# A change to a kernel

A Trainium2 kernel in raw Bass. Each change is traced through the code before it is run; then its result is given, and at the end why.

## The inputs

From the reference program:

~~~python
kernel_name = 'mk_prb_d1_jaxref_r8_e1c778'
~~~

The reference program's inputs, by name, type and shape:

~~~text
L0_attn_x: float32 [1, 1024, 256]
L0_attn_Wq: float32 [256, 256]
L0_attn_Wk: float32 [256, 256]
L0_attn_Wv: float32 [256, 256]
L0_attn_Wg: float32 [256, 16]
L0_attn_bg: float32 [16]
L0_attn_Wo: float32 [256, 256]
L0_attn_bo: float32 [256]
L0_ffn_W_q: float32 [256, 128]
L0_ffn_keys: float32 [2, 64, 64]
L0_ffn_down_embed: float32 [512, 256]
L0_ffn_up_embed: float32 [512, 256]
L0_ffn_gate_w: float32 [256, 1024]
L0_ffn_up_w: float32 [256, 1024]
L0_ffn_down_w: float32 [1024, 256]
~~~

## The kernel

This version passes the check below. Parts that the changes do not touch are left out, as marked.

~~~python
from contextlib import ExitStack
import concourse.bass as bass
from concourse import mybir
F32 = mybir.dt.float32
F32R = mybir.dt.float32r
BF16 = mybir.dt.bfloat16
U32 = mybir.dt.uint32
ALU = mybir.AluOpType
ACT = mybir.ActivationFunctionType
AX = mybir.AxisListType
P = 128
N_TOK = 1024
HID = 256
KC = HID // P
NT = N_TOK // P
NG = NT
HEADS = 16
D = HID // HEADS
HG = 2
HPG = HEADS // HG
PAIRS = HEADS // 2
PW = 3 * D
TILE = 32
INTER = 1024
MC = INTER // P
NEXP = 512
EC = NEXP // P
NKEY = 64
TOPK = 8
NXI = NEXP // NKEY
EPS_DEN = 1e-6
EPS_LN = 1e-5
BETA_MIN, BETA_MAX = 0.8, 0.9995
MARK = -3.0e38
HALVES = 2
HT = N_TOK // HALVES
GPH = NG // HALVES
CPH = NT // HALVES
RANKED = 2
SPREAD = 32.0
HI, LO = 0, 1
PASSES = ((HI, HI), (HI, LO), (LO, HI))
FRONT = 4
START, PERIOD = 3, 7
def main_order():
    order = []
    for half in range(HALVES):
# ... lines 48 to 57 left out
def place_order(order):
    places = []
    for kind, i in order:
        if kind == "fin0":
            places += [("pT", i), ("fin", i)] if i % GPH == 0 else [("fin", i)]
        elif kind == "fin1":
            places += [("pT", i + 1)] if i % GPH < GPH - 1 else []
        elif kind != "fin2":
            places.append((kind, i))
    return places
ORDER = main_order()
PLACES = place_order(ORDER)
PLACE_OF = {what: n for n, what in enumerate(PLACES)}
CONST_PARTS = [("ident", P), ("xno", NXI * TOPK), ("chunkcol", NT), ("parity", 2), ("key32", NKEY), ("rank1", TOPK), ("causal", P),
               ("headblock", P), ("cos", NT * D), ("sin", NT * D), ("headrows", HG * P)]
def const_columns():
    at, out = 0, {}
    for name, n in CONST_PARTS:
        out[name] = (at, at + n)
        at += n
    return out, at
def build(nc, x, w_qk, w_vr, w_gu, w_de, w_down, w_ue, w_o, bg, bo, consts, out):
# ... lines 80 to 83 left out
    with ExitStack() as ctx:
        def sb(name, shape, dt=F32):
            return ctx.enter_context(nc.sbuf_tensor(name, shape, dt))
        def sem(name):
            return ctx.enter_context(nc.semaphore(name))
        bank = [ctx.enter_context(nc.psum_tensor(f"bank{i}", [P, 512], F32)) for i in range(8)]
# ... lines 90 to 96 left out
        yT = sb("yT", [P, HG, HT])
# ... lines 98 to 100 left out
        ROPES = 2
        ropeA = sb("ropeA", [P, ROPES, 2 * HID])
        def q_masked(c):
            return ring[:, c % 2, 0:2 * HG * P].rearrange("p (u o n) -> p u o n", u=HG, o=2)
        def q_plain(c):
            return ring[:, c % 2, 2 * HG * P:3 * HG * P].rearrange("p (u n) -> p u n", u=HG)
        def k_plain(c):
            return ring[:, c % 2, 3 * HG * P:4 * HG * P].rearrange("p (u n) -> p u n", u=HG)
        coef = sb("coef", [P, 2, EC, P])
# ... lines 110 to 113 left out
        state = sb("state", [P, HG, P])
# ... lines 115 to 119 left out
        WQK, WVG, WQR, KEYS = range(4)
        EARLY = ((KC, 2 * HID), (KC, HID + HEADS), (KC, P), (2, 2 * NKEY))
        N_EARLY = sum(k * n for k, n in EARLY)
        early = sb("early", [P, N_EARLY])
        early_p = sb("early_p", [P, 2, N_EARLY - 4 * NKEY], F32R)
        sc = early[:, 0:2048].rearrange("p (s b n) -> p s b n", s=2, b=2)
        def early_at(i):
            return sum(k * n for k, n in EARLY[:i])
        def early_w(i, part=None):
            k, n = EARLY[i]
            t = early if part is None else early_p[:, part]
            return t[:, early_at(i):early_at(i + 1)].rearrange("p (k n) -> p k n", k=k)
# ... lines 132 to 134 left out
        def stage(w):
            return (prob2[:, w] if w < 2 else mid2[:, w - 2]).rearrange("p (k n) -> p k n", k=KC)
        sil = sb("sil", [P, 2, HT])
        phi = sb("phi", [P, NT, 2 * HID])
# ... lines 139 to 167 left out
        upd = sb("upd", [P, HG, P])
        zt = sb("zt", [P, 2, HID])
# ... lines 170 to 173 left out
        enddec = sb("enddec", [P, HG, NT])
        den = sb("den", [P, HEADS])
        qscale = sb("qscale", [P, 2, HEADS])
        def con(name):
            a, b = cols[name]
            return cst[:, a:b] if b <= n_kept else recur[:, a - n_kept:b - n_kept]
        ident = con("ident")
        names = """x0_in x1_in x2_in x3_in ident_in rope_in kept_in headrows_in qk_in vr_in gu0_in gu1_in gu2_in gu3_in de_in down_in
            bg_in bo_in ue_in wo_in x_again0 x_again1 x_again2 x_again3 v_zero ones_ready stat_ready aggr_ready std_in
            std_ready rstd_ready xn_ready xnT_done xnT_hi xnT_lo qk_w_hi qk_w_lo vr_w_hi vr_w_lo gu_hi gu0_lo gu1_lo gu2_lo gu3_lo
            qr_done qrT_ready route_done route_ready z_ready zb_ready zexp_ready zden_ready zrec_ready beta_ready
            betaT_done decT_ready dec_done dec_ready rdec_ready endcol_ready enddec_done enddec_ready qk_done v_done v_ready
            ropeAB_ready rot_ready feat_in phi_ready kp_ready deT_hi deT_lo top_ready topi_ready xi_ready yi_ready pair_ready
            pair8_ready marked_ready chosen_ready pexp_ready tdif_ready etop_ready wdif_ready xw_exp yw_exp psel_ready rowcount_ready
            rowsum_ready total_ready rtotal_ready ymatch_ready yrank_ready xmatch_ready xmatchc_ready xcount_ready beyond_ready
            beyond1_ready xw_ready prob0_ready prob1_ready prob2_ready prob_ready zc_done zt_ready qz_ready densum_ready den_ready
            qscale_ready qs_ready tr_done k_ready qp_ready qm_ready s_done sc_ready u_done upd_ready state_ready y_done yT_ready
            gate_done up_done silu_ready mlp_ready h_done h_ready pT_done coef_ready fin_done xb_ready fin_ready
            out_done""".split()
        S = {n: sem(n) for n in names}
        block = ctx.enter_context(nc.Block())
        def group_cols(g, within=N_TOK):
            T, j = divmod(g % (2 * within // (2 * P)), 2)
            return slice(T * 2 * P + j, (T + 1) * 2 * P - 1 + j, 2)
        def steps(n):
            return [(c, n - START - PERIOD * c) for c in range(NT) if 0 <= n - START - PERIOD * c <= 8]
        def place(kind, i):
            return bank[PLACE_OF[kind, i] % 3]
        def wait_place_free(eng, kind, i):
            n = PLACE_OF[kind, i]
# ... lines 204 to 218 left out
            elif was == "pT":
                eng.wait_ge(S["coef_ready"], j + 1)
            else:
                eng.wait_ge(S["fin_ready"], j + 1)
        def gate_up(w, part):
            at = (w // 2) * 2 * HID
            return (gate_p, up_p)[w % 2][:, part, :, at:at + 2 * HID]
        def split_weights(eng, ops, w):
            eng.wait_ge(S["gu_hi"], w + 1)
            ops.tensor_tensor(gate_up(w, LO), stage(w), gate_up(w, HI).bitcast(F32), ALU.subtract).then_inc(S[f"gu{w}_lo"], 1)
        @block.sync
        def _(sp):
            def x_in(T):
                sp.dma_start(x_sb[:, 2 * T:2 * T + 2, :].rearrange("p j d -> p (j d)"), x_g[:, T, :]).then_inc(S[f"x{T}_in"], 16)
            def gate_up_in(w):
                sp.dma_start(stage(w), w_gu[:, w, :].rearrange("p (k n) -> p k n", k=KC)).then_inc(S[f"gu{w}_in"], 16)
# ... lines 235 to 252 left out
            for T in range(NG // 2):
                sp.wait_ge(S["u_done"], T + 1)
                sp.dma_start(phi[:, T, :], x_g[:, T, :]).then_inc(S[f"x_again{T}"], 16)
            for T in range(NG // 2):
                sp.wait_ge(S["fin_ready"], 2 * T + 2)
                sp.dma_start(out_g[:, T, :], phi[:, T, :]).then_inc(S["out_done"], 16)
            sp.wait_ge(S["out_done"], 16 * (NG // 2))
        @block.gpsimd
        def _(pool):
# ... lines 262 to 268 left out
            def weights_lo():
                pool.wait_ge(S["vr_w_hi"], 1)
                at = slice(early_at(WVG), early_at(KEYS))
                g.tensor_tensor(early_p[:, LO, at], early[:, at], early_p[:, HI, at].bitcast(F32), ALU.subtract).then_inc(S["vr_w_lo"], 1)
            def rotate(t):
                pool.wait_ge(S["ropeAB_ready"], 2 * t + 2)
                a, b = (z.rearrange("p (h s d) -> p h s d", s=2, d=D // 2) for z in (ropeA[:, t % ROPES], phi[:, t]))
                for s in range(2):
                    g.tensor_tensor(a[:, :, s, :], a[:, :, s, :], b[:, :, 1 - s, :], ALU.add).then_inc(S["rot_ready"], 1)
            def key_scale(t):
                pool.wait_ge(S["phi_ready"], t + 1)
                pool.wait_ge(S["rdec_ready"], 1)
                kk = phi[:, t, HID:2 * HID].rearrange("p (h d) -> p h d", d=D)
                g.tensor_tensor(kk, kk, rdec[:, t].unsqueeze(2).broadcast_to([P, HEADS, D]), ALU.mult).then_inc(S["kp_ready"], 1)
            def query_dot(c):
                pool.wait_ge(S["zt_ready"], c + 1)
                if c >= 1:
                    pool.wait_ge(S["densum_ready"], c)
                g.tensor_tensor(qz[:], phi[:, c, 0:HID], zt[:, c % 2], ALU.mult).then_inc(S["qz_ready"], 1)
            def query_scale(c):
                pool.wait_ge(S["qscale_ready"], c + 1)
                pool.wait_ge(S["qz_ready"], c + 1)
                qq = phi[:, c, 0:HID].rearrange("p (h d) -> p h d", d=D)
                g.tensor_tensor(qq, qq, qscale[:, c % 2].unsqueeze(2).broadcast_to([P, HEADS, D]), ALU.mult).then_inc(S["qs_ready"], 1)
            def pair_sums():
                for side in range(2):
                    pool.wait_ge(S["top_ready"], NG * side + NG)
                g.tensor_tensor(pair.rearrange("p g (a b) -> p g a b", b=TOPK),
                                top[:, 0].unsqueeze(3).broadcast_to([P, NG, TOPK, TOPK]),
                                top[:, 1].unsqueeze(2).broadcast_to([P, NG, TOPK, TOPK]), ALU.add).then_inc(S["pair_ready"], 1)
            def weight_exponents():
                for side in range(2):
                    pool.wait_ge(S["top_ready"], NG * side + NG)
                g.tensor_tensor(etop[:], top, top[:, :, :, 0:1].broadcast_to([P, 2, NG, TOPK]), ALU.subtract).then_inc(S["tdif_ready"], 1)
                g.tensor_tensor(xw[:], route[:, 0, :, 0:NXI], top[:, 0, :, 0:1].broadcast_to([P, NG, NXI]), ALU.subtract).then_inc(S["wdif_ready"], 1)
                g.tensor_tensor(yw[:], route[:, 1], top[:, 1, :, 0:1].broadcast_to([P, NG, NKEY]), ALU.subtract).then_inc(S["wdif_ready"], 1)
            def weigh_pairs():
                pool.wait_ge(S["etop_ready"], 1)
                pool.wait_ge(S["marked_ready"], NG)
                g.tensor_tensor(pair.rearrange("p g (a b) -> p g a b", b=TOPK),
                                etop[:, 0].unsqueeze(3).broadcast_to([P, NG, TOPK, TOPK]),
                                etop[:, 1].unsqueeze(2).broadcast_to([P, NG, TOPK, TOPK]), ALU.mult).then_inc(S["pexp_ready"], 1)
                pool.wait_ge(S["chosen_ready"], 1)
                pool.wait_ge(S["pexp_ready"], 1)
                g.tensor_tensor(pair, pair, chosen, ALU.mult).then_inc(S["psel_ready"], 1)
            def count_x():
                pool.wait_ge(S["xmatch_ready"], 1)
                pool.wait_ge(S["rowcount_ready"], 1)
                g.tensor_tensor(xmatch, xmatch, rowcount[:].unsqueeze(2).broadcast_to([P, NG, NXI, TOPK]), ALU.mult).then_inc(S["xmatchc_ready"], 1)
            def scale_xw():
                pool.wait_ge(S["xw_exp"], 1)
                pool.wait_ge(S["rtotal_ready"], 1)
                g.tensor_tensor(xw[:], xw[:], rtotal[:].unsqueeze(2).broadcast_to([P, NG, NXI]), ALU.mult).then_inc(S["xw_ready"], 1)
            def probabilities(q):
                b = q % GPH
                pool.wait_ge(S["prob0_ready"], q + 1)
                pool.wait_ge(S["yw_exp"], 1)
                g.tensor_tensor(prob[:, b], prob[:, b], yw[:, q].unsqueeze(1).broadcast_to([P, NXI, NKEY]), ALU.mult).then_inc(S["prob1_ready"], 1)
                pool.wait_ge(S["prob1_ready"], q + 1)
                pool.wait_ge(S["xw_ready"], 1)
                g.tensor_tensor(prob[:, b], prob[:, b], xw[:, q].unsqueeze(2).broadcast_to([P, NXI, NKEY]), ALU.mult).then_inc(S["prob2_ready"], 1)
                pool.wait_ge(S["prob2_ready"], q + 1)
                pool.wait_ge(S["beyond1_ready"], 2)
                g.tensor_tensor(prob[:, b, NXI - 1, NKEY - 1:NKEY], prob[:, b, NXI - 1, NKEY - 1:NKEY], beyond1[:, q:q + 1], ALU.add).then_inc(S["prob_ready"], 1)
            def add_bias(T):
                pool.wait_ge(S[f"x_again{T}"], 16)
                pool.wait_ge(S["bo_in"], 16)
                g.tensor_tensor(fin[:, 2 * T:2 * T + 2], fin[:, 2 * T:2 * T + 2], bo_sb[:].unsqueeze(1).broadcast_to([P, 2, HID]), ALU.add).then_inc(S["xb_ready"], 1)
# ... lines 337 to 347 left out
            for n, (kind, i) in enumerate(ORDER):
                for c, step in steps(n):
                    if step == 1:
                        query_dot(c)
                    if step == 2:
                        query_scale(c)
                    if step == 3 and 2 <= c + 1 < NT:
                        key_scale(c + 1)
                if kind == "qk":
# ... lines 357 to 370 left out
        def _(act):
            a = nc.scalar
            def root(T):
                act.wait_ge(S["std_in"], T + 1)
                a.activation(std[:, 2 * T:2 * T + 2], std[:, 2 * T:2 * T + 2], ACT.Sqrt).then_inc(S["std_ready"], 1)
            def early_hi(first, last, when, event):
                act.wait_ge(S[when], 16)
                at = slice(early_at(first), early_at(last))
                a.activation(early_p[:, HI, at], early[:, at], ACT.Copy).then_inc(S[event], 1)
            def xnT_hi(g):
                act.wait_ge(S["xnT_done"], g + 1)
                a.activation(xnT[:, HI, :, group_cols(g)], bank[g % 3][:, 0:2 * P].rearrange("p (k n) -> p k n", k=KC), ACT.Copy).then_inc(S["xnT_hi"], 1)
            def copy_queries(half):
                act.wait_ge(S["qr_done"], half + 1)
                a.activation(qrT[:, half * 512:half * 512 + 512], bank[half][:], ACT.Copy).then_inc(S["qrT_ready"], 1)
            def copy_route(half):
                act.wait_ge(S["route_done"], half + 1)
                a.activation(route[:, half].rearrange("p g n -> p (g n)"), bank[3 + half][:], ACT.Copy).then_inc(S["route_ready"], 1)
            def copy_v(t):
                act.wait_ge(S["v_done"], t + 1)
                b = bank[6 + t % 2]
                a.activation(vpad[:, t].rearrange("p r (s d) -> p r s d", d=D)[:, :, 0:3:2, :],
                             b[:, 0:HID].rearrange("p (r s d) -> p r s d", s=2, d=D), ACT.Copy).then_inc(S["v_ready"], 1)
                a.activation(beta[:, t * HEADS:(t + 1) * HEADS], b[:, HID:HID + HEADS], ACT.Copy).then_inc(S["z_ready"], 1)
            def weights_hi(w):
                act.wait_ge(S[f"gu{w}_in"], 16)
                a.activation(gate_up(w, HI), stage(w), ACT.Copy).then_inc(S["gu_hi"], 1)
            def deT_hi():
                act.wait_ge(S["de_in"], 16)
                a.activation(deT[:, HI], de_sb, ACT.Copy).then_inc(S["deT_hi"], 1)
            def features(t):
                act.wait_ge(S["rot_ready"], 2 * t + 2)
                a.activation(phi[:, t], ropeA[:, t % ROPES], ACT.Relu).then_inc(S["feat_in"], 1)
                a.activation(ropeA[:, t % ROPES], ropeA[:, t % ROPES], ACT.Exp).then_inc(S["feat_in"], 1)
            def silu(u):
                act.wait_ge(S["gate_done"], u + 1)
                if u >= 2:
                    act.wait_ge(S["mlp_ready"], u - 1)
                a.activation(sil[:, u % 2], place("gate", u)[:], ACT.Silu).then_inc(S["silu_ready"], 1)
            def copy_heads(c):
                act.wait_ge(S["tr_done"], c + 1)
                if c >= 2:
                    act.wait_ge(S["y_done"], c - 1)
                kq = bank[5][:].rearrange("p (w u n) -> p w u n", w=2, u=HG)
                a.activation(k_plain(c), kq[:, 1], ACT.Copy).then_inc(S["k_ready"], 1)
                for o in range(2):
                    a.activation(q_masked(c)[:, :, o, :], kq[:, 0], ACT.Copy, scale=con("parity")[:, o:o + 1]).then_inc(S["qm_ready"], 1)
                a.activation(q_plain(c), kq[:, 0], ACT.Copy).then_inc(S["qp_ready"], 1)
            def copy_y(c):
                act.wait_ge(S["y_done"], c + 1)
                if c >= CPH:
                    act.wait_ge(S["fin_done"], 2 * ((c - CPH) // 2) + 2)
                at = (c % CPH) * P
                a.activation(yT[:, :, at:at + P], bank[7][:, 0:HID].rearrange("p (u n) -> p u n", u=HG), ACT.Copy).then_inc(S["yT_ready"], 1)
            def expert_silu(v):
                act.wait_ge(S["h_done"], v + 1)
                if v == 0:
                    act.wait_ge(S["rowsum_ready"], 1)
                    act.wait_ge(S["xcount_ready"], 1)
                if v == EC:
                    act.wait_ge(S["coef_ready"], GPH)
                a.activation(hT[:, v % EC, :], place("h", v)[:], ACT.Silu).then_inc(S["h_ready"], 1)
            root(0)
            root(1)
            xnT_hi(0)
            xnT_hi(1)
            early_hi(WQK, WVG, "qk_in", "qk_w_hi")
            xnT_hi(2)
            xnT_hi(3)
            early_hi(WVG, KEYS, "vr_in", "vr_w_hi")
            root(2)
            root(3)
            xnT_hi(4)
            xnT_hi(5)
            weights_hi(0)
            xnT_hi(6)
            xnT_hi(7)
            weights_hi(1)
            features(0)
            act.wait_ge(S["v_zero"], 1)
            for t in range(4):
                copy_v(t)
            features(1)
            for t in range(4, NT):
                copy_v(t)
            weights_hi(2)
# ... lines 457 to 465 left out
            act.wait_ge(S["dec_done"], 1)
            a.activation(dec[:].rearrange("p t h -> p (t h)"), bank[5][:, 0:P], ACT.Copy).then_inc(S["dec_ready"], 1)
            act.wait_ge(S["tdif_ready"], 1)
            a.activation(etop[:], etop[:], ACT.Exp).then_inc(S["etop_ready"], 1)
# ... lines 470 to 472 left out
            for n, (kind, i) in enumerate(ORDER):
                if kind == "gate":
                    silu(i)
                if kind == "h":
                    expert_silu(i)
                for c, step in steps(n):
                    if step == 3:
                        copy_heads(c)
                    if step == 7:
                        copy_y(c)
                if n == 8:
# ... lines 484 to 487 left out
        def _(pe):
            t_ = nc.tensor
            def product(out_, pairs_):
                n = len(pairs_) * len(PASSES)
                i = 0
                for lhs, rhs in pairs_:
                    for a, b in PASSES:
                        mm = t_.matmul(out_, lhs(a), rhs(b), start=i == 0, stop=i == n - 1)
                        i += 1
                return mm
            def transpose_xn(g):
                pe.wait_ge(S["xn_ready"], g + 1)
                if g >= 3:
                    pe.wait_ge(S["xnT_lo"], g - 2)
                for k in range(KC):
                    mm = t_.transpose(bank[g % 3][:, k * P:(k + 1) * P], xn[:, g % 2, k * P:(k + 1) * P], ident)
                mm.then_inc(S["xnT_done"], 1)
            def queries(half):
                pe.wait_ge(S["vr_w_lo"], 1)
                pe.wait_ge(S["xnT_lo"], NG)
                product(bank[half][:], [(lambda s, k=k: early_w(WQR, s)[:, k, :], lambda s, k=k: xnT[:, s, k, half * 512:half * 512 + 512])
                                        for k in range(KC)]).then_inc(S["qr_done"], 1)
            def routing(half):
                pe.wait_ge(S["qrT_ready"], half + 1)
                pe.wait_ge(S["ropeAB_ready"], 2 * FRONT)
                for i in range(4):
                    c = (4 * half + i) * P
                    mm = t_.matmul(bank[3 + half][:, i * P:(i + 1) * P], qrT[:, c:c + P], early_w(KEYS)[:, half, :], start=True, stop=True)
                mm.then_inc(S["route_done"], 1)
            def v_and_z(t):
                if t == 0:
                    pe.wait_ge(S["vr_w_lo"], 1)
                if t % 2 == 0:
                    pe.wait_ge(S["xnT_lo"], t + 2)
                if t >= 2:
                    pe.wait_ge(S["z_ready"], t - 1)
                product(bank[6 + t % 2][:, 0:HID + HEADS], [(lambda s, k=k: xnT[:, s, k, t * P:(t + 1) * P], lambda s, k=k: early_w(WVG, s)[:, k, :])
                                                            for k in range(KC)]).then_inc(S["v_done"], 1)
            def queries_keys(t):
                if t < FRONT:
                    o = bank[3 + t % 3]
                    if t == 0:
                        pe.wait_ge(S["qk_w_lo"], 1)
                    if t % 2 == 0:
                        pe.wait_ge(S["xnT_lo"], t + 2)
                    if t >= 3:
                        pe.wait_ge(S["ropeAB_ready"], 2 * (t - 2))
                else:
                    o = place("qk", t)
                    wait_place_free(pe, "qk", t)
                product(o[:], [(lambda s, k=k: xnT[:, s, k, t * P:(t + 1) * P], lambda s, k=k: early_w(WQK, s)[:, k, :])
                               for k in range(KC)]).then_inc(S["qk_done"], 1)
            def beta_transpose():
                pe.wait_ge(S["ropeAB_ready"], 2 * FRONT)
                pe.wait_ge(S["beta_ready"], 1)
                t_.transpose(bank[5][:, 0:P], beta, ident).then_inc(S["betaT_done"], 1)
            def decay_transpose():
                pe.wait_ge(S["decT_ready"], 1)
                t_.transpose(bank[5][:, 0:P], decT, ident).then_inc(S["dec_done"], 1)
                pe.wait_ge(S["endcol_ready"], 1)
                pe.wait_ge(S["headrows_in"], 16)
                pe.wait_ge(S["z_ready"], NT)
                for hg in range(HG):
                    mm = t_.matmul(bank[7][:, hg * NT:(hg + 1) * NT], headrows[:, hg * P:(hg + 1) * P], endcol[:], start=True, stop=True)
                mm.then_inc(S["enddec_done"], 1)
            def gate_or_up(kind, u):
                w_p, first, event = (gate_p, 0, "gate_done") if kind == "gate" else (up_p, 1, "up_done")
                m, half = u % MC, u // MC
                if half == 0 and m % 4 == 0:
                    pe.wait_ge(S[f"gu{first + 2 * (m // 4)}_lo"], 1)
                wait_place_free(pe, kind, u)
                product(place(kind, u)[:], [(lambda s, k=k: w_p[:, s, k, m * P:(m + 1) * P], lambda s, k=k: xnT[:, s, k, half * HT:(half + 1) * HT])
                                            for k in range(KC)]).then_inc(S[event], 1)
            def down_embed_products(v):
                e, half = v % EC, v // EC
                if v == 0:
                    pe.wait_ge(S["deT_lo"], 1)
                wait_place_free(pe, "h", v)
                product(place("h", v)[:], [(lambda s, k=k: deT[:, s, k, e * P:(e + 1) * P], lambda s, k=k: xnT[:, s, k, half * HT:(half + 1) * HT])
                                           for k in range(KC)]).then_inc(S["h_done"], 1)
            def denominators(c):
                pe.wait_ge(S["kp_ready"], c + 1)
                if c == 0:
                    pe.wait_ge(S["kept_in"], 16)
                    pe.wait_ge(S["z_ready"], NT)
                else:
                    pe.wait_ge(S["upd_ready"], 2 * c)
                zb = bank[6][:, 0:HID]
                mm = t_.matmul(zb, con("causal"), phi[:, c, HID:2 * HID], start=True, stop=c == 0)
                if c >= 1:
                    pe.wait_ge(S["zt_ready"], c)
                    mm = t_.matmul(zb, ident[:, P - 1:P].broadcast_to([P, P]), zt[:, (c - 1) % 2], start=False, stop=True)
                mm.then_inc(S["zc_done"], 1)
            def head_transposes(c):
                pe.wait_ge(S["qs_ready"], c + 1)
                if c == 0:
                    pe.wait_ge(S["dec_ready"], 1)
                else:
                    pe.wait_ge(S["qp_ready"], c)
                for i in range(2 * HG):
                    mm = t_.transpose(bank[5][:, i * P:(i + 1) * P], phi[:, c, i * P:(i + 1) * P], ident)
                mm.then_inc(S["tr_done"], 1)
            def scores(c, half):
                pe.wait_ge(S["k_ready"], c + 1)
                pe.wait_ge(S["qm_ready"], 2 * c + 2)
                n = 2 * c + half
                if n >= 1:
                    pe.wait_ge(S["sc_ready"], 2 * n)
                else:
                    pe.wait_ge(S["route_ready"], 2)
                for u in range(HG):
                    for b in range(2):
                        at = slice(TILE * (2 * half + b), TILE * (2 * half + b) + TILE)
                        mm = t_.matmul(bank[3 + b][:, u * 2 * P:(u + 1) * 2 * P], k_plain(c)[at, u, :],
                                       q_masked(c)[at, u, :, :].rearrange("p o n -> p (o n)"), start=True, stop=True)
                        if u == HG - 1:
                            mm.then_inc(S["s_done"], 1)
            def chunk_update(c):
                if c == 0:
                    pe.wait_ge(S["v_ready"], NT)
                pe.wait_ge(S["zt_ready"], c + 1)
                for hg in range(HG):
                    mm = t_.matmul(bank[6][:, hg * P:(hg + 1) * P], phi[:, c, HID + hg * P:HID + (hg + 1) * P],
                                   vpad[:, c, 4 * hg:4 * hg + 4, :].rearrange("p r (s d) -> p r s d", d=D)[:, :, 0:3:2, :], start=True, stop=True)
                mm.then_inc(S["u_done"], 1)
            def outputs(c):
                pe.wait_ge(S["sc_ready"], 4 * c + 4)
                if c == 0:
                    pe.wait_ge(S["enddec_ready"], 1)
                else:
                    pe.wait_ge(S["yT_ready"], c)
                    pe.wait_ge(S["state_ready"], 2 * c)
                    pe.wait_ge(S["qp_ready"], c + 1)
                    for u in range(HG):
                        t_.matmul(bank[7][:, u * P:(u + 1) * P], state[:, u, :], q_plain(c)[:, u, :], start=u == 0, stop=False, skip_group_check=True)
                for u in range(HG):
                    for o in range(2):
                        for tile in range(4):
                            at = (2 * u + o) * P
                            mm = t_.matmul(bank[7][TILE * tile:TILE * tile + TILE, u * P:(u + 1) * P],
                                           vpad[:, c, 4 * u + tile, o * D:o * D + TILE], sc[:, tile // 2, tile % 2, at:at + P],
                                           start=c == 0 and u == 0 and o == 0, stop=u == HG - 1 and o == 1, skip_group_check=True)
                mm.then_inc(S["y_done"], 1)
            def prob_transposes(g):
                wait_place_free(pe, "pT", g)
                pe.wait_ge(S["prob_ready"], g + 1)
                for e in range(EC):
                    mm = t_.transpose(place("pT", g)[:, e * P:(e + 1) * P], prob[:, g % GPH, 2 * e:2 * e + 2, :].rearrange("p i j -> p (i j)"), ident)
                mm.then_inc(S["pT_done"], 1)
            def down_products(g, part):
                o = place("fin", g)[:, 0:HID]
                if part == 0:
                    if g % GPH == 0:
                        prob_transposes(g)
                    wait_place_free(pe, "fin", g)
                    pe.wait_ge(S["mlp_ready"], (g // GPH + 1) * MC)
                    if g == 0:
                        pe.wait_ge(S["down_in"], 16)
                for m in range(4 * part, 4 * part + 4):
                    t_.matmul(o, mid[:, m, group_cols(g, HT)], down[:, m, :], start=m == 0, stop=False)
                if part == 1 and g % GPH < GPH - 1:
                    prob_transposes(g + 1)
            def last_products(g):
                o = place("fin", g)[:, 0:HID]
                if g == 0:
                    pe.wait_ge(S["wo_in"], 16)
                    pe.wait_ge(S["ue_in"], 16)
                pe.wait_ge(S["yT_ready"], 2 * (g // 2) + 2)
                for k in range(HG):
                    t_.matmul(o, yT[:, k, group_cols(g, HT)], wo[:, k, :], start=False, stop=False)
                pe.wait_ge(S["coef_ready"], g + 1)
                for e in range(EC):
                    mm = t_.matmul(o, coef[:, g % 2, e, :], ue[:, e, :], start=False, stop=e == EC - 1)
                mm.then_inc(S["fin_done"], 1)
            pe.wait_ge(S["ident_in"], 16)
            for g in range(4):
# ... lines 664 to 673 left out
            queries_keys(3)
            for t in range(2, NT):
                v_and_z(t)
            queries(0)
            queries(1)
            routing(0)
            routing(1)
            beta_transpose()
            for n, (kind, i) in enumerate(ORDER):
                if kind in ("gate", "up"):
                    gate_or_up(kind, i)
                elif kind == "h":
                    down_embed_products(i)
                elif kind == "qk":
                    queries_keys(i)
                elif kind == "fin2":
                    last_products(i)
                else:
                    down_products(i, 0 if kind == "fin0" else 1)
                if n == 0:
                    decay_transpose()
                for c, step in steps(n):
                    if step == 0:
                        denominators(c)
                    if step == 3:
                        head_transposes(c)
                    if step == 5:
                        scores(c, 0)
                        if c < NT - 1:
                            chunk_update(c)
                    if step == 6:
                        scores(c, 1)
                    if step == 7:
                        outputs(c)
        @block.vector
        def _(dve):
            v = nc.vector
            def statistics(T):
                dve.wait_ge(S[f"x{T}_in"], 16)
                for g in (2 * T, 2 * T + 1):
                    v.bn_stats(stats[:, g, :], x_sb[:, g, :]).then_inc(S["stat_ready"], 1)
                for g in (2 * T, 2 * T + 1):
                    dve.wait_ge(S["stat_ready"], g + 1)
                    v.bn_aggr(mv[:, g, :], stats[:, g, :]).then_inc(S["aggr_ready"], 1)
                dve.wait_ge(S["aggr_ready"], 2 * T + 2)
                v.tensor_scalar(std[:, 2 * T:2 * T + 2], mv[:, 2 * T:2 * T + 2, 1], EPS_LN, None, ALU.add).then_inc(S["std_in"], 1)
            def xnT_lo(g):
                dve.wait_ge(S["xnT_hi"], g + 1)
                gc = group_cols(g)
                v.tensor_tensor(xnT[:, LO, :, gc], bank[g % 3][:, 0:2 * P].rearrange("p (k n) -> p k n", k=KC), xnT[:, HI, :, gc].bitcast(F32),
                                ALU.subtract).then_inc(S["xnT_lo"], 1)
            def rope(t):
                dve.wait_ge(S["qk_done"], t + 1)
                if t == 0:
                    dve.wait_ge(S["rope_in"], 16)
                o = bank[3 + t % 3] if t < FRONT else place("qk", t)
                if t >= ROPES:
                    dve.wait_ge(S["phi_ready"], t - ROPES + 1)
                b = o[:].rearrange("p (h d) -> p h d", d=D)
                for z, w in ((ropeA[:, t % ROPES], "cos"), (phi[:, t], "sin")):
                    v.tensor_tensor(z.rearrange("p (h d) -> p h d", d=D), b,
                                    con(w)[:, t * D:(t + 1) * D].unsqueeze(1).broadcast_to([P, 2 * HEADS, D]), ALU.mult).then_inc(S["ropeAB_ready"], 1)
            def feature(t):
                dve.wait_ge(S["feat_in"], 2 * t + 2)
                v.scalar_tensor_tensor(phi[:, t, :], ropeA[:, t % ROPES], 1.0, phi[:, t], ALU.min, ALU.add).then_inc(S["phi_ready"], 1)
            def gate_bias():
                dve.wait_ge(S["z_ready"], NT)
                dve.wait_ge(S["bg_in"], 16)
                b3 = beta.rearrange("p (t h) -> p t h", h=HEADS)
                v.tensor_tensor(b3, b3, bg_sb[:].unsqueeze(1).broadcast_to([P, NT, HEADS]), ALU.add).then_inc(S["zb_ready"], 1)
            def gate_decay():
                dve.wait_ge(S["zexp_ready"], 1)
                v.tensor_scalar(beta, beta, 1.0, None, ALU.add).then_inc(S["zden_ready"], 1)
                dve.wait_ge(S["zden_ready"], 1)
                v.reciprocal(beta, beta).then_inc(S["zrec_ready"], 1)
                dve.wait_ge(S["zrec_ready"], 1)
                v.tensor_scalar(beta, beta, BETA_MIN, BETA_MAX, ALU.max, ALU.min).then_inc(S["beta_ready"], 1)
            def scan_decay():
                dve.wait_ge(S["betaT_done"], 1)
                dve.wait_ge(S["ones_ready"], 1)
                v.tensor_tensor_scan(decT, bank[5][:, 0:P], ones, 1.0, ALU.mult, ALU.min).then_inc(S["decT_ready"], 1)
                dve.wait_ge(S["decT_ready"], 1)
                v.tensor_scalar(endcol[:], con("chunkcol"), decT[:, P - 1:P], None, ALU.mult).then_inc(S["endcol_ready"], 1)
            def keep_decay():
                dve.wait_ge(S["dec_ready"], 1)
                v.reciprocal(rdec[:].rearrange("p t h -> p (t h)"), dec[:].rearrange("p t h -> p (t h)")).then_inc(S["rdec_ready"], 1)
                dve.wait_ge(S["enddec_done"], 1)
                v.tensor_copy(enddec[:].rearrange("p k t -> p (k t)"), bank[7][:, 0:HG * NT]).then_inc(S["enddec_ready"], 1)
            def early_lo():
                dve.wait_ge(S["qk_w_hi"], 1)
                at = slice(early_at(WQK), early_at(WVG))
                v.tensor_tensor(early_p[:, LO, at], early[:, at], early_p[:, HI, at].bitcast(F32), ALU.subtract).then_inc(S["qk_w_lo"], 1)
            def embed_lo():
                dve.wait_ge(S["deT_hi"], 1)
                v.tensor_tensor(deT[:, LO], de_sb, deT[:, HI].bitcast(F32), ALU.subtract).then_inc(S["deT_lo"], 1)
            def best(side):
                dve.wait_ge(S["route_ready"], side + 1)
                for g in range(NG):
                    v.max(top[:, side, g, :], route[:, side, g, :]).then_inc(S["top_ready"], 1)
            def best_at(side):
                for g in range(NG):
                    dve.wait_ge(S["top_ready"], NG * side + g + 1)
                    v.max_index(topi[:, side, g, :], top[:, side, g, :], route[:, side, g, :]).then_inc(S["topi_ready"], 1)
            def best_pairs():
                dve.wait_ge(S["pair_ready"], 1)
                for g in range(NG):
                    v.max(pair8[:, g, :], pair[:, g, :]).then_inc(S["pair8_ready"], 1)
            def mark_pairs():
                for g in range(NG):
                    dve.wait_ge(S["pair8_ready"], g + 1)
                    v.match_replace(chosen[:, g, :], pair8[:, g, :], pair[:, g, :], MARK).then_inc(S["marked_ready"], 1)
            def indices():
                dve.wait_ge(S["topi_ready"], 2 * NG)
                v.tensor_copy(xi[:], topi[:, 0]).then_inc(S["xi_ready"], 1)
                v.tensor_scalar(yi[:], topi[:, 1], SPREAD, None, ALU.mult).then_inc(S["yi_ready"], 1)
                dve.wait_ge(S["yi_ready"], 1)
                v.tensor_tensor(yi[:], yi[:], con("rank1").unsqueeze(1).broadcast_to([P, NG, TOPK]), ALU.add).then_inc(S["yi_ready"], 1)
            def count_pairs():
                dve.wait_ge(S["marked_ready"], NG)
                v.tensor_scalar(chosen, chosen, MARK, None, ALU.is_equal).then_inc(S["chosen_ready"], 1)
                dve.wait_ge(S["chosen_ready"], 1)
                v.tensor_reduce(rowcount[:], chosen.rearrange("p g (a b) -> p g a b", b=TOPK), AX.X, ALU.add).then_inc(S["rowcount_ready"], 1)
            def match_x():
                dve.wait_ge(S["xi_ready"], 1)
                v.tensor_tensor(xmatch, xi[:].unsqueeze(2).broadcast_to([P, NG, NXI, TOPK]),
                                con("xno").rearrange("p (i a) -> p i a", a=TOPK).unsqueeze(1).broadcast_to([P, NG, NXI, TOPK]), ALU.is_equal).then_inc(S["xmatch_ready"], 1)
# ... lines 800 to 814 left out
            def rank_y(n):
                gs = slice(n * RANKED, (n + 1) * RANKED)
                dve.wait_ge(S["yi_ready"], 2)
                if n >= 1:
                    dve.wait_ge(S["yrank_ready"], n)
                v.tensor_tensor(ymatch[:], con("key32").unsqueeze(1).unsqueeze(3).broadcast_to([P, RANKED, NKEY, TOPK]),
                                yi[:, gs, :].unsqueeze(2).broadcast_to([P, RANKED, NKEY, TOPK]), ALU.subtract).then_inc(S["ymatch_ready"], 1)
                dve.wait_ge(S["ymatch_ready"], n + 1)
                v.tensor_reduce(yrank[:, gs, :], ymatch[:], AX.X, ALU.min, apply_absolute_value=True).then_inc(S["yrank_ready"], 1)
            def prob_mask(g):
                dve.wait_ge(S["xcount_ready"], 1)
                dve.wait_ge(S["yrank_ready"], g // RANKED + 1)
                if g < GPH:
                    for w in range(2):
                        dve.wait_ge(S[f"gu{w}_lo"], 1)
                else:
                    dve.wait_ge(S["pT_done"], g - GPH + 1)
                v.tensor_tensor(prob[:, g % GPH], yrank[:, g].unsqueeze(1).broadcast_to([P, NXI, NKEY]),
                                xcount[:, g].unsqueeze(2).broadcast_to([P, NXI, NKEY]), ALU.is_le).then_inc(S["prob0_ready"], 1)
            def mlp(u):
                dve.wait_ge(S["silu_ready"], u + 1)
                dve.wait_ge(S["up_done"], u + 1)
                if u >= MC:
                    dve.wait_ge(S["fin_done"], GPH)
                elif u >= 4:
                    dve.wait_ge(S[f"gu{2 + (u - 4) // 2}_lo"], 1)
                v.tensor_tensor(mid[:, u % MC, :], sil[:, u % 2], place("up", u)[:], ALU.mult).then_inc(S["mlp_ready"], 1)
            def key_sums(c):
                dve.wait_ge(S["zc_done"], c + 1)
                dve.wait_ge(S["dec_ready"], 1)
                if c >= 2:
                    dve.wait_ge(S["qz_ready"], c - 1)
                v.tensor_tensor(zt[:, c % 2].rearrange("p (h d) -> p h d", d=D), bank[6][:, 0:HID].rearrange("p (h d) -> p h d", d=D),
                                dec[:, c].unsqueeze(2).broadcast_to([P, HEADS, D]), ALU.mult).then_inc(S["zt_ready"], 1)
            def query_weights(c):
                dve.wait_ge(S["qz_ready"], c + 1)
                v.tensor_reduce(den[:], qz[:].rearrange("p (h d) -> p h d", d=D), AX.X, ALU.add).then_inc(S["densum_ready"], 1)
                dve.wait_ge(S["densum_ready"], c + 1)
                v.scalar_tensor_tensor(den[:], den[:], EPS_DEN, rdec[:, c], ALU.add, ALU.mult).then_inc(S["den_ready"], 1)
                dve.wait_ge(S["den_ready"], c + 1)
                if c >= 2:
                    dve.wait_ge(S["qs_ready"], c - 1)
                v.reciprocal(qscale[:, c % 2], den[:]).then_inc(S["qscale_ready"], 1)
            def mask(c, half):
                if half == 0 and c >= 1:
                    dve.wait_ge(S["y_done"], c)
                for b in range(2):
                    dve.wait_ge(S["s_done"], 4 * c + 2 * half + b + 1)
                    v.tensor_tensor(sc[:, half, b, :].rearrange("p (i n) -> p i n", n=P), bank[3 + b][:].rearrange("p (i n) -> p i n", n=P),
                                    con("causal").unsqueeze(1).broadcast_to([P, 4, P]), ALU.mult).then_inc(S["sc_ready"], 1)
            def chunk_sum(c):
                dve.wait_ge(S["u_done"], c + 1)
                if c >= 1:
                    dve.wait_ge(S["state_ready"], 2 * c)
                for hg in range(HG):
                    v.scalar_tensor_tensor(upd[:, hg], bank[6][:, hg * P:(hg + 1) * P], enddec[:, hg, c:c + 1],
                                           con("headblock"), ALU.mult, ALU.mult).then_inc(S["upd_ready"], 1)
            def advance_state(c):
                if c >= 1:
                    dve.wait_ge(S["y_done"], c + 1)
                for hg in range(HG):
                    dve.wait_ge(S["upd_ready"], 2 * c + hg + 1)
                    if c == 0:
                        v.tensor_copy(state[:, hg], upd[:, hg]).then_inc(S["state_ready"], 1)
                    else:
                        v.scalar_tensor_tensor(state[:, hg], state[:, hg], enddec[:, hg, c:c + 1], upd[:, hg], ALU.mult, ALU.add).then_inc(S["state_ready"], 1)
            def coef_product(g):
                dve.wait_ge(S["pT_done"], g + 1)
                dve.wait_ge(S["h_ready"], (g // GPH + 1) * EC)
                if g >= 2:
                    dve.wait_ge(S["fin_done"], g - 1)
                v.tensor_tensor(coef[:, g % 2], place("pT", g)[:].rearrange("p (e n) -> p e n", n=P),
                                hT[:, :, group_cols(g, HT)], ALU.mult).then_inc(S["coef_ready"], 1)
            def finish(g):
                dve.wait_ge(S["fin_done"], g + 1)
                dve.wait_ge(S["xb_ready"], g // 2 + 1)
                v.tensor_tensor(fin[:, g], place("fin", g)[:, 0:HID], fin[:, g], ALU.add).then_inc(S["fin_ready"], 1)
            def normalise(T):
                dve.wait_ge(S["std_ready"], T + 1)
                v.reciprocal(rstd[:, 2 * T:2 * T + 2], std[:, 2 * T:2 * T + 2]).then_inc(S["rstd_ready"], 1)
                dve.wait_ge(S["rstd_ready"], T + 1)
                for g in (2 * T, 2 * T + 1):
                    if g >= 2:
                        dve.wait_ge(S["xnT_done"], g - 1)
                    v.tensor_scalar(xn[:, g % 2, :], x_sb[:, g, :], mv[:, g, 0:1], rstd[:, g:g + 1], ALU.subtract, ALU.mult).then_inc(S["xn_ready"], 1)
# ... lines 900 to 932 left out
            for n, (kind, i) in enumerate(ORDER):
# ... lines 934 to 954 left out
                if n in (37, 39, 41, 43):
                    prob_mask(GPH + (n - 37) // 2)
                for c, step in steps(n):
                    if step == 8 and c < NT - 1:
                        advance_state(c)
                    if step == 2:
                        query_weights(c)
                if kind == "up":
# ... lines 963 to 971 left out
                if kind == "fin2":
                    finish(i)
                for c, step in steps(n):
                    if step == 6:
                        mask(c, 1)
                    if step == 0:
                        key_sums(c)
                    if step == 5:
                        mask(c, 0)
                        if c < NT - 1:
                            chunk_sum(c)
def constants():
# ... lines 984 to 986 left out
    def put(name, a):
        lo, hi = cols[name]
        c[:, lo:hi] = np.broadcast_to(np.asarray(a, np.float32).reshape(-1 if np.ndim(a) == 1 else P, *([] if np.ndim(a) == 1 else [-1])), (P, hi - lo))
    p = np.arange(P)
    put("ident", np.eye(P))
# ... lines 992 to 994 left out
    half = D // 2
    inv_freq = np.float32(1.0) / np.float32(10000.0) ** (np.arange(half, dtype=np.float32) / np.float32(half))
    token = (np.arange(NT)[None, :] * P + p[:, None]).astype(np.float32) % np.float32(N_TOK)
    freqs = token[:, :, None] * inv_freq.astype(np.float32)
    put("cos", np.concatenate([np.cos(freqs)] * 2, axis=2).reshape(P, -1))
# ... lines 1000 to 1002 left out
    put("xno", np.repeat(np.arange(NXI), TOPK))
    put("chunkcol", p[:, None] // HEADS == np.arange(NT)[None])
    put("headrows", (p[:, None] % HEADS == (np.arange(HEADS).repeat(D))[None]))
    return c
def kernel(**inputs):
# ... lines 1008 to 1010 left out
    def rows(w):
        w = np.asarray(w)
        return w.reshape(-1, P, w.shape[1]).transpose(1, 0, 2)
    def lay(*parts):
        return np.ascontiguousarray(np.concatenate([a.reshape(P, -1) for a in parts], axis=1))
    w = {n.split("_", 2)[2]: np.asarray(inputs[n]) for n in inputs}
    keys = np.zeros((P, 2, 2 * NKEY), np.float32)
    for half in range(2):
# ... lines 1019 to 1032 left out
    }
    nc = bacc.Bacc("TRN2", target_bir_lowering=False, num_devices=1)
    args = []
    for name, a in arrays.items():
        arrays[name] = a = np.ascontiguousarray(a)
        args.append(nc.dram_tensor(name, a.shape, mybir.dt.from_np(a.dtype), kind="ExternalInput").ap())
    arrays["constants"] = constants()
    args.append(nc.dram_tensor("constants", arrays["constants"].shape, F32, kind="ExternalInput").ap())
    out = nc.dram_tensor("out", (1, N_TOK, HID), F32, kind="ExternalOutput").ap()
# ... lines 1042 to 1045 left out
~~~

## The check

Each version is built for the chip and then run in the instruction-level simulator with its race detector on. The run must end, and the outputs must be finite and agree with the reference within bounds. A version can fail by a data race, a semaphore race, a deadlock, NaN or inf, wrong values, a read of memory that it has not written, or a refusal by the build. The simulator fills memory that was never written with NaN and refuses most reads of bytes that still belong to an earlier tile.

## Change 1, to the kernel above

~~~diff
--- before.py
+++ after.py
@@ -421,7 +421,7 @@
                 if c >= CPH:
                     act.wait_ge(S["fin_done"], 2 * ((c - CPH) // 2) + 2)
                 at = (c % CPH) * P
-                a.activation(yT[:, :, at:at + P], bank[7][:, 0:HID].rearrange("p (u n) -> p u n", u=HG), ACT.Copy).then_inc(S["yT_ready"], 1)
+                a.activation(yT[:, :, at:at + P], bank[6][:, 0:HID].rearrange("p (u n) -> p u n", u=HG), ACT.Copy).then_inc(S["yT_ready"], 1)
             def expert_silu(v):
                 act.wait_ge(S["h_done"], v + 1)
                 if v == 0:
@@ -569,10 +569,10 @@
                 pe.wait_ge(S["kp_ready"], c + 1)
                 if c == 0:
                     pe.wait_ge(S["kept_in"], 16)
-                    pe.wait_ge(S["z_ready"], NT)
+                    pe.wait_ge(S["enddec_ready"], 1)
                 else:
                     pe.wait_ge(S["upd_ready"], 2 * c)
-                zb = bank[6][:, 0:HID]
+                zb = bank[7][:, 0:HID]
                 mm = t_.matmul(zb, con("causal"), phi[:, c, HID:2 * HID], start=True, stop=c == 0)
                 if c >= 1:
                     pe.wait_ge(S["zt_ready"], c)
@@ -583,22 +583,24 @@
                 if c == 0:
                     pe.wait_ge(S["dec_ready"], 1)
                 else:
-                    pe.wait_ge(S["qp_ready"], c)
+                    pe.wait_ge(S["sc_ready"], 4 * c)
                 for i in range(2 * HG):
                     mm = t_.transpose(bank[5][:, i * P:(i + 1) * P], phi[:, c, i * P:(i + 1) * P], ident)
                 mm.then_inc(S["tr_done"], 1)
-            def scores(c, half):
+            def scores(c):
                 pe.wait_ge(S["k_ready"], c + 1)
                 pe.wait_ge(S["qm_ready"], 2 * c + 2)
-                n = 2 * c + half
-                if n >= 1:
-                    pe.wait_ge(S["sc_ready"], 2 * n)
+                pe.wait_ge(S["qp_ready"], c + 1)
+                if c >= 1:
+                    pe.wait_ge(S["sc_ready"], 4 * c)
+                    pe.wait_ge(S["yT_ready"], c)
                 else:
                     pe.wait_ge(S["route_ready"], 2)
+                    pe.wait_ge(S["z_ready"], NT)
                 for u in range(HG):
-                    for b in range(2):
-                        at = slice(TILE * (2 * half + b), TILE * (2 * half + b) + TILE)
-                        mm = t_.matmul(bank[3 + b][:, u * 2 * P:(u + 1) * 2 * P], k_plain(c)[at, u, :],
+                    for tile in range(4):
+                        at = slice(TILE * tile, TILE * tile + TILE)
+                        mm = t_.matmul(bank[3 + tile][:, u * 2 * P:(u + 1) * 2 * P], k_plain(c)[at, u, :],
                                        q_masked(c)[at, u, :, :].rearrange("p o n -> p (o n)"), start=True, stop=True)
                         if u == HG - 1:
                             mm.then_inc(S["s_done"], 1)
@@ -607,24 +609,21 @@
                     pe.wait_ge(S["v_ready"], NT)
                 pe.wait_ge(S["zt_ready"], c + 1)
                 for hg in range(HG):
-                    mm = t_.matmul(bank[6][:, hg * P:(hg + 1) * P], phi[:, c, HID + hg * P:HID + (hg + 1) * P],
+                    mm = t_.matmul(bank[7][:, hg * P:(hg + 1) * P], phi[:, c, HID + hg * P:HID + (hg + 1) * P],
                                    vpad[:, c, 4 * hg:4 * hg + 4, :].rearrange("p r (s d) -> p r s d", d=D)[:, :, 0:3:2, :], start=True, stop=True)
                 mm.then_inc(S["u_done"], 1)
             def outputs(c):
                 pe.wait_ge(S["sc_ready"], 4 * c + 4)
-                if c == 0:
-                    pe.wait_ge(S["enddec_ready"], 1)
-                else:
-                    pe.wait_ge(S["yT_ready"], c)
+                if c >= 1:
                     pe.wait_ge(S["state_ready"], 2 * c)
                     pe.wait_ge(S["qp_ready"], c + 1)
                     for u in range(HG):
-                        t_.matmul(bank[7][:, u * P:(u + 1) * P], state[:, u, :], q_plain(c)[:, u, :], start=u == 0, stop=False, skip_group_check=True)
+                        t_.matmul(bank[6][:, u * P:(u + 1) * P], state[:, u, :], q_plain(c)[:, u, :], start=u == 0, stop=False, skip_group_check=True)
                 for u in range(HG):
                     for o in range(2):
                         for tile in range(4):
                             at = (2 * u + o) * P
-                            mm = t_.matmul(bank[7][TILE * tile:TILE * tile + TILE, u * P:(u + 1) * P],
+                            mm = t_.matmul(bank[6][TILE * tile:TILE * tile + TILE, u * P:(u + 1) * P],
                                            vpad[:, c, 4 * u + tile, o * D:o * D + TILE], sc[:, tile // 2, tile % 2, at:at + P],
                                            start=c == 0 and u == 0 and o == 0, stop=u == HG - 1 and o == 1, skip_group_check=True)
                 mm.then_inc(S["y_done"], 1)
@@ -698,11 +697,9 @@
                     if step == 3:
                         head_transposes(c)
                     if step == 5:
-                        scores(c, 0)
+                        scores(c)
                         if c < NT - 1:
                             chunk_update(c)
-                    if step == 6:
-                        scores(c, 1)
                     if step == 7:
                         outputs(c)
         @block.vector
@@ -844,7 +841,7 @@
                 dve.wait_ge(S["dec_ready"], 1)
                 if c >= 2:
                     dve.wait_ge(S["qz_ready"], c - 1)
-                v.tensor_tensor(zt[:, c % 2].rearrange("p (h d) -> p h d", d=D), bank[6][:, 0:HID].rearrange("p (h d) -> p h d", d=D),
+                v.tensor_tensor(zt[:, c % 2].rearrange("p (h d) -> p h d", d=D), bank[7][:, 0:HID].rearrange("p (h d) -> p h d", d=D),
                                 dec[:, c].unsqueeze(2).broadcast_to([P, HEADS, D]), ALU.mult).then_inc(S["zt_ready"], 1)
             def query_weights(c):
                 dve.wait_ge(S["qz_ready"], c + 1)
@@ -859,15 +856,16 @@
                 if half == 0 and c >= 1:
                     dve.wait_ge(S["y_done"], c)
                 for b in range(2):
-                    dve.wait_ge(S["s_done"], 4 * c + 2 * half + b + 1)
-                    v.tensor_tensor(sc[:, half, b, :].rearrange("p (i n) -> p i n", n=P), bank[3 + b][:].rearrange("p (i n) -> p i n", n=P),
+                    tile = 2 * half + b
+                    dve.wait_ge(S["s_done"], 4 * c + tile + 1)
+                    v.tensor_tensor(sc[:, half, b, :].rearrange("p (i n) -> p i n", n=P), bank[3 + tile][:].rearrange("p (i n) -> p i n", n=P),
                                     con("causal").unsqueeze(1).broadcast_to([P, 4, P]), ALU.mult).then_inc(S["sc_ready"], 1)
             def chunk_sum(c):
                 dve.wait_ge(S["u_done"], c + 1)
                 if c >= 1:
                     dve.wait_ge(S["state_ready"], 2 * c)
                 for hg in range(HG):
-                    v.scalar_tensor_tensor(upd[:, hg], bank[6][:, hg * P:(hg + 1) * P], enddec[:, hg, c:c + 1],
+                    v.scalar_tensor_tensor(upd[:, hg], bank[7][:, hg * P:(hg + 1) * P], enddec[:, hg, c:c + 1],
                                            con("headblock"), ALU.mult, ALU.mult).then_inc(S["upd_ready"], 1)
             def advance_state(c):
                 if c >= 1:
~~~

### Trace

1. The hunks, in the diff's order.
- `copy_y`: the ACT read moves from `bank[7]` to `bank[6]`.
- `denominators`: `zb` moves to `bank[7]`, and the c=0 wait on `z_ready` becomes `enddec_ready`.
- `head_transposes`: `qp_ready >= c` becomes `sc_ready >= 4*c`.
- `scores`: one call per chunk, four tiles into banks 3, 4, 5 and 6, with waits on `qp_ready`, `sc_ready`, `yT_ready`, and `z_ready` for c=0.
- `chunk_update`: output moves to bank 7.
- `outputs`: output moves to bank 6, losing its `enddec_ready` and `yT_ready` waits.
- PE main loop: the step 6 call is gone.
- `key_sums` and `chunk_sum`: reads move to bank 7.
- `mask`: the bank becomes `3 + tile`.

2. Bank 7, first use. Can `denominators(0)` overwrite something still being read? Earlier users are `v_and_z` with odd t, read by `copy_v`, then the end-decay matmuls, read by `keep_decay`. PE runs `decay_transpose` at n=0, which holds `pe.wait_ge(S["z_ready"], NT)`, and PE therefore has that order already. `enddec_ready` increments on the DVE copy out of `bank[7][:, 0:HG * NT]`. The new wait covers that read.

3. Could that earlier wait deadlock? `denominators(0)` is at n=3 and already waits `kp_ready >= 1`, which needs `rdec_ready` from `keep_decay`. The enddec copy is the next instruction in `keep_decay`, waiting only on `enddec_done`. PE issues that at n=0, from `endcol_ready`, `headrows_in` and `z_ready`. None of these depends on n=3. The call site of `keep_decay` is left out, but its two instructions sit together. No cycle.

4. Bank 7, steady state. For c=0: `denominators` gives `zc_done`=1, `key_sums` reads bank 7 and gives `zt_ready`=1, `chunk_update(0)` waits `zt_ready >= 1` and writes, `chunk_sum` reads and brings `upd_ready` to 2, and `denominators(1)` waits `upd_ready >= 2`. For c=4 the wait is 8, exactly the reads through c=3. For c=7 there is no chunk update, and `upd_ready >= 14` is met by c=6. All three functions moved together, and so did both readers. Every writer follows the prior reader.

5. Bank 5, now shared by transposes and tile 2. Does `scores(c)` overwrite it while ACT is still copying? ACT reads it four times in `copy_heads`: one `k_ready`, two `qm_ready`, one `qp_ready`. `scores(c)` waits c+1, 2c+2 and c+1, so all four reads are complete. Next, `mask(c, 1)` with b=0 reads bank 5 as the third increment of the chunk. `head_transposes(c+1)` waits `sc_ready >= 4*(c+1)`, past that read. At c=0 the earlier occupant is the decay transpose, held by `dec_ready`. The dropped `qp_ready >= c` was met by PE itself inside `scores(c-1)`. Closed on both sides.

6. Bank 6, now shared by tile 3 and the output accumulation. First trip: `scores(0)` waits `z_ready >= 8`, after the second ACT read of each `copy_v`; ACT is strict FIFO in the Trainium skill's PSUM page, and the PE wait on z was also the old guard. Then `mask(0, 1)` with b=1 reads bank 6 and brings `sc_ready` to 4; `outputs(0)` waits 4 before writing. `copy_y(0)` waits `y_done >= 1` and gives `yT_ready`=1. `scores(1)` waits `yT_ready >= 1`. Middle trip c=4: `yT_ready >= 4`, masks reach 20, outputs wait 20. Last, c=7: `yT_ready >= 7`, then 32. The removed `yT_ready` wait in `outputs` is subsumed by the one in `scores` on the same engine, and `enddec_ready` by `denominators(0)`.

7. Written bits in bank 6. Scores now leave bits set over all 512 columns. Does `outputs` add onto scores? At c=0 the first four matmuls, u=0, o=0, one per 32-partition quadrant, have `start` true. By the Trainium skill's PSUM page, that clears the whole bank in the quadrant; o=1 then adds on u=0's columns, and u=1's first write overwrites because its bits are clear. At c>=1 the state matmul with u=0 covers 128 partitions and clears all quadrants; u=1 overwrites, and the tiles then add. Values stay right.

8. Row tiles. The skill warns of two row tiles writing one bank. Here tile t always writes bank 3+t, in both u trips, so the four concurrent row tiles have four distinct banks. Later full-row writes to banks 5 and 6 wait for masks, and `chunk_update` behind the scores goes to bank 7. The collision does not arise.

9. Counts on `s_done`. Increments occur at u=1, tiles 0 to 3, so they total four per chunk in tile order; matmuls complete in program order. `mask` waits 4c+tile+1: for c=2 these are 9, 10, 11, 12. For tile 0, u=0 precedes u=1 on PE, so both column halves of bank 3 are written. While DVE reads bank 3, PE is writing another bank.

10. `sc` layout and reuse. Tile 2·half+b still lands in `sc[:, half, b]`, and `outputs` reads `sc[:, tile // 2, tile % 2]`. `mask(c, 0)` waits `y_done >= c` before overwriting; `mask(c, 1)` follows on DVE. `sc` overlaps `early`, including key columns 1824 to 2048, but `scores(0)` waits `route_ready >= 2`, so routing has consumed the keys.

11. Does the earlier `yT_ready` wait make a cycle? `scores(c)` is at n=3+7c+5, and `copy_y(c-1)` at n=3+7c, five items earlier. For c=5, `copy_y(4)` at n=38 needs `fin_done >= 2`, and PE now blocks at n=43 rather than 45. For c=7, `copy_y(6)` at n=52 needs `fin_done >= 4`, and PE blocks at 57. `main_order` is left out. The printed lines place first-half finishing early: DVE's `prob_mask(4)` at n=37 needs `pT_done >= 1`, the one at n=43 needs 4, and `mlp(8)` needs `fin_done >= 4`, so second-half gate/up work with its three rotating banks must come after the four fins. Thirty-two gate/up items, four qk, eight h and 24 fin items fit first-half fins ending near n=35. The narrow two-item shift should not matter.

12. Other PE to DVE waits: `mask(c, 1)` at step 6 now has its scores earlier, and `head_transposes(c)` at step 3 waits for masks issued at step 6 of c-1, n four items earlier. No backward dependence.

13. Weighing. Operands stay legal: one PSUM input per DVE instruction, and outputs within one bank. The riskiest new access is tile 3's write into bank 6 over the previous chunk's y, closed by `pe.wait_ge(S["yT_ready"], c)`, with `sc_ready >= 4c+4` on the other side. What remains is the hidden order in step 11 and any bank 6 or 7 use in left-out lines. The forecast is a pass.

Verdict before the run: it passes the check (chance of passing: 92 in 100).

### Result

The version passed the check. It also gave the right result on a Trainium2 chip.

## Why change 1 passed

A near version deadlocked:

~~~text
DeadlockException: Deadlock detected!
simulate(): machine quiescent with 41 timeline(s) still parked — deadlock:
  Core 0: PE waits for DVE, DVE waits for PE.
  Core 0: PE is stuck at I-803 (Matmult, kernel.py:630): zt_ready (Sem204) is 1 and must be >= 2. DVE I-1848 (TensorTensor, kernel.py:8
~~~

From that version to this one:

~~~diff
--- before.py
+++ after.py
@@ -422,5 +422,5 @@
                     act.wait_ge(S["fin_done"], 2 * ((c - CPH) // 2) + 2)
                 at = (c % CPH) * P
-                a.activation(yT[:, :, at:at + P], bank[7][:, 0:HID].rearrange("p (u n) -> p u n", u=HG), ACT.Copy).then_inc(S["yT_ready"], 1)
+                a.activation(yT[:, :, at:at + P], bank[6][:, 0:HID].rearrange("p (u n) -> p u n", u=HG), ACT.Copy).then_inc(S["yT_ready"], 1)
             def expert_silu(v):
                 act.wait_ge(S["h_done"], v + 1)
@@ -594,4 +594,5 @@
                 if c >= 1:
                     pe.wait_ge(S["sc_ready"], 4 * c)
+                    pe.wait_ge(S["yT_ready"], c)
                 else:
                     pe.wait_ge(S["route_ready"], 2)
@@ -608,6 +609,4 @@
                     pe.wait_ge(S["v_ready"], NT)
                 pe.wait_ge(S["zt_ready"], c + 1)
-                if c >= 1:
-                    pe.wait_ge(S["yT_ready"], c)
                 for hg in range(HG):
                     mm = t_.matmul(bank[7][:, hg * P:(hg + 1) * P], phi[:, c, HID + hg * P:HID + (hg + 1) * P],
@@ -616,17 +615,14 @@
             def outputs(c):
                 pe.wait_ge(S["sc_ready"], 4 * c + 4)
-                if c < NT - 1:
-                    pe.wait_ge(S["zt_ready"], c + 2)
                 if c >= 1:
-                    pe.wait_ge(S["yT_ready"], c)
                     pe.wait_ge(S["state_ready"], 2 * c)
                     pe.wait_ge(S["qp_ready"], c + 1)
                     for u in range(HG):
-                        t_.matmul(bank[7][:, u * P:(u + 1) * P], state[:, u, :], q_plain(c)[:, u, :], start=u == 0, stop=False, skip_group_check=True)
+                        t_.matmul(bank[6][:, u * P:(u + 1) * P], state[:, u, :], q_plain(c)[:, u, :], start=u == 0, stop=False, skip_group_check=True)
                 for u in range(HG):
                     for o in range(2):
                         for tile in range(4):
                             at = (2 * u + o) * P
-                            mm = t_.matmul(bank[7][TILE * tile:TILE * tile + TILE, u * P:(u + 1) * P],
+                            mm = t_.matmul(bank[6][TILE * tile:TILE * tile + TILE, u * P:(u + 1) * P],
                                            vpad[:, c, 4 * u + tile, o * D:o * D + TILE], sc[:, tile // 2, tile % 2, at:at + P],
                                            start=c == 0 and u == 0 and o == 0, stop=u == HG - 1 and o == 1, skip_group_check=True)
~~~

The place that broke in the near version is the turn-taking on `bank[7]` between the output accumulator, which ACT reads, and z, which DVE reads. In the near version the output used `bank[7]`, shared with `denominators`, and `outputs(c)` waited `zt_ready >= c + 2` for c < NT - 1.

The printed loops make that wait impossible at c=0. `steps(10)` yields (0, 7) before (1, 0), so PE reaches `outputs(0)` before `denominators(1)`. `zt_ready` = 2 comes only from `key_sums(1)`, which waits `zc_done >= 2`, and that increment belongs to `denominators(1)`, still behind the stuck matmul. The message fits: I-803 sees 1 and needs 2. Counted from the hunk header, line 630 of the near version is the tile matmul of `outputs`, so a wait for 2 there is `outputs(0)`. DVE I-1848 is likely in `key_sums(1)`; the message is cut before naming DVE's semaphore.

Here the output moves to `bank[6]` and that wait is gone. In the chunk steps of the printed loop `bank[7]` carries only z and the update, closed by `upd_ready >= 2*c` and `zt_ready >= c+1`. `bank[6]` is shared by tile 3 and y: `pe.wait_ge(S["yT_ready"], c)` in `scores` holds tile 3 until `copy_y` has read the previous y, and `sc_ready >= 4*c + 4` holds y until tile 3 is read.

The deciding rule comes from the code: an in-order queue must not wait on a result that needs a later instruction of the same queue.

The trace in hindsight. The forecast was right. Step 6 decided it with the `bank[6]` chain, together with step 4 for `bank[7]`. Two statements in it are false, though neither changes the verdict. Step 7 says that the scores leave bits set over all 512 columns. Each score matmul has `start=True`, so the u=1 matmul clears the bits of the u=0 columns in the same bank, and only columns 256 to 511 stay set. The `start` in `outputs` clears those as well, so its conclusion holds. Step 4 counts "All three functions" beside both readers, but only two functions write `bank[7]` in the chunk steps of the loop, `denominators` and `chunk_update`.

Recounted and confirmed: `s_done` 9 to 12 for c=2, `upd_ready` 8 for c=4 and 14 for c=7, and key columns 1824 to 2048. `scores(5)` is at n=43 against `copy_y(4)` at 38.

The trace never set `outputs(c)` beside `denominators(c+1)` within one n, where the near version locked. Step 11 rested on the left-out `main_order` and guessed "ending near n=35". The pass settles that doubt, and that of hidden uses of banks 6 and 7, for the simulator. The chip run gave the right result.

To carry over. When PSUM banks are reassigned in a software-pipelined loop, run each new wait against the issue order inside one trip, since a wait on the next chunk's result deadlocks if the same queue issues that chunk's producer later. Then check both directions of handover for every newly shared bank.
